# A change to a kernel

A Trainium2 kernel in raw Bass. Each change is traced through the code before it is run; then its result is given, and at the end why.

## The inputs

From the reference program:

~~~python
kernel_name = 'mk_seq_preln_d4_jaxref_r8_82fd76'
~~~

The reference program's inputs, by name, type and shape:

~~~text
L0_attn_x: float32 [2, 1024, 256]
L0_attn_Wq: float32 [256, 256]
L0_attn_bq: float32 [256]
L0_attn_Wk: float32 [256, 256]
L0_attn_bk: float32 [256]
L0_attn_Wv: float32 [256, 256]
L0_attn_bv: float32 [256]
L0_attn_Wo: float32 [256, 256]
L0_attn_bo: float32 [256]
L0_ffn_in_gamma: float32 [256]
L0_ffn_in_beta: float32 [256]
L0_ffn_agg_w: float32 [256, 256]
L0_ffn_agg_b: float32 [256]
L0_ffn_pn_gamma: float32 [256]
L0_ffn_pn_beta: float32 [256]
L0_ffn_d1_w: float32 [256, 1024]
L0_ffn_d1_b: float32 [1024]
L0_ffn_d2_w: float32 [1024, 256]
L0_ffn_d2_b: float32 [256]
L0_ffn_bc_w: float32 [256, 256]
L0_ffn_bc_b: float32 [256]
L0_ffn_gate_w: float32 [256, 256]
L0_ffn_gate_b: float32 [256]
L0_ffn_out_gamma: float32 [256]
L0_ffn_out_beta: float32 [256]
L1_attn_Wq: bfloat16 [4, 256, 256]
L1_attn_bq: bfloat16 [4, 256]
L1_attn_Wk: bfloat16 [4, 256, 256]
L1_attn_bk: bfloat16 [4, 256]
L1_attn_Wv: bfloat16 [4, 256, 256]
L1_attn_bv: bfloat16 [4, 256]
L1_attn_Wo: bfloat16 [4, 256, 256]
L1_attn_bo: bfloat16 [4, 256]
L1_ffn_w_norm: float32 [256]
L1_ffn_w_router: float32 [256, 32]
L1_ffn_w_gate: float32 [32, 256, 176]
L1_ffn_w_up: float32 [32, 256, 176]
L1_ffn_w_down: float32 [32, 176, 256]
L1_ffn_sw_gate: float32 [256, 704]
L1_ffn_sw_up: float32 [256, 704]
L1_ffn_sw_down: float32 [704, 256]
L1_ffn_w_shared_gate: float32 [256, 1]
L2_attn_ln_w: float32 [256]
L2_attn_ln_b: float32 [256]
L2_attn_in_proj_w: float32 [1288, 256]
L2_attn_dt_bias: float32 [8]
L2_attn_A_log: float32 [8]
L2_attn_Dp: float32 [8]
L2_attn_norm_w: float32 [512]
L2_attn_out_proj_w: float32 [256, 512]
L2_attn_fc1_w: float32 [1024, 256]
L2_attn_fc1_b: float32 [1024]
L2_attn_fc2_w: float32 [256, 1024]
L2_attn_fc2_b: float32 [256]
L2_ffn_gate_w: float32 [8, 256]
L2_ffn_expert_gate: float32 [8, 176, 256]
L2_ffn_expert_up: float32 [8, 176, 256]
L2_ffn_expert_down: float32 [8, 256, 176]
L2_ffn_shared_gate: float32 [352, 256]
L2_ffn_shared_up: float32 [352, 256]
L2_ffn_shared_down: float32 [256, 352]
L3_attn_w_qkvz: float32 [8192, 256]
L3_attn_w_ba: float32 [64, 256]
L3_attn_conv_w: float32 [6144, 1, 4]
L3_attn_A_log: float32 [32]
L3_attn_dt_bias: float32 [32]
L3_attn_norm_weight: float32 [64]
L3_attn_w_out: float32 [256, 2048]
L3_ffn_w_gate_up: float32 [2048, 256]
L3_ffn_w_proj: float32 [256, 1024]
~~~

## The kernel

This version passes the check below. Parts that the changes do not touch are left out, as marked.

~~~python
import numpy as np
from contextlib import ExitStack
import concourse.bass as bass
from concourse import mybir
FIRST_STAGE, LAST_STAGE = 0, 7
F32 = mybir.dt.float32
BF16 = mybir.dt.bfloat16
I32 = mybir.dt.int32
U32 = mybir.dt.uint32
ALU = mybir.AluOpType
ACT = mybir.ActivationFunctionType
AX = mybir.AxisListType
P = 128
B, S, H = 2, 1024, 256
# ... lines 15 to 28 left out
        self.ps = es.enter_context(nc.psum_tensor("ps", [P, 8, BANK], F32))
class Phase:
    def __init__(self, core, tag):
        self.core, self.nc, self.tag, self.es, self.sems = core, core.nc, tag, ExitStack(), []
# ... lines 33 to 124 left out
def attention0(core):
    nc, ps, hT, dram = core.nc, core.ps, core.hT, core.dram
    with Phase(core, "a0") as ph:
# ... lines 128 to 202 left out
        def _(pe):
            def project(n):
                f, i, c = pairs[n]
                bank = 2 * (n % 4) if f == 0 else 6
                if f == 0 and n >= 4:
                    pe.wait_ge(rotd, 2 * (n - 4) + 2)
                if f == 1:
                    pe.wait_ge(rotd, 2 * n)
                pe.wait_ge(wload1 if f else wload0, 16)
                for s in range(2):
                    for k in range(KC):
                        last = pe.matmul(ps[:, bank + s, :], wqk[:, f, k, 2 * c + s, :], hT[:, k, i * BANK:(i + 1) * BANK],
                                         start=(k == 0), stop=(k == KC - 1))
                last.then_inc(proj, 1)
# ... lines 217 to 447 left out
def thought0(core):
    nc, ps, hT, dram = core.nc, core.ps, core.hT, core.dram
    with Phase(core, "f0") as ph:
# ... lines 451 to 476 left out
        def _(sp):
            for dst, name in ((cols, "f0_cols"), (agg, "f0_agg"), (gate_w, "f0_gate_w")):
                sp.dma_start(dst[:], dram[name]).then_inc(load_first, 16)
            for dst, name in ((d1, "f0_d1"), (d2, "f0_d2"), (bc, "f0_bc"), (bc_b, "f0_bc_b"), (gate_b, "f0_row_gate_b"), (out_g, "f0_row_g"), (out_b, "f0_row_b")):
                src = dram[name]
                if name.startswith("f0_row"):
                    src = src.broadcast_to([P, H])
# ... lines 484 to 667 left out
    nc, ps, hT, dram = core.nc, core.ps, core.hT, core.dram
# ... lines 669 to 887 left out
EG = 4
DROPPED = float(1 << 20)
def experts1(core):
    nc = core.nc
    with Phase(core, "m1") as outer:
# ... lines 893 to 898 left out
        wgu, wd = outer.sb("wgu", [P, 2, EG, KC, 2 * F1]), outer.sb("wd", [FH1, 2, EG, 2, H])
# ... lines 900 to 903 left out
    ps, hT = core.ps, core.hT
# ... lines 905 to 930 left out
def route1(core, rows_in, wv, gidx, sgu, sd, sgate, wgu, wd):
    nc, ps, hT, dram, x1 = core.nc, core.ps, core.hT, core.dram, core.h
    with Phase(core, "r1") as ph:
        wn, wr = ph.sb("wn", [P, H]), ph.sb("wr", [P, KC, E1 + 1])
        before, base = ph.sb("before", [P, P]), ph.sb("base", [P, E1])
# ... lines 936 to 996 left out
        def _(act):
# ... lines 998 to 1001 left out
            for u in range(NT // 2):
                act.wait_ge(turned, u + 1)
                act.activation(hT[:, :, u * 2 * P:(u + 1) * 2 * P], ps[:, u % 4, :].rearrange("p (k n) -> p k n", k=KC),
                               ACT.Copy).then_inc(hT_ready, 1)
# ... lines 1006 to 1112 left out
def expert_rows1(core, rows_in, rows_out, wgu, wd):
    nc, ps, dram = core.nc, core.ps, core.dram
    with Phase(core, "e1") as ph:
# ... lines 1116 to 1127 left out
        def _(sp):
# ... lines 1129 to 1132 left out
            with sp.Fori(1, NG // 2) as i:
                for s in range(2):
# ... lines 1135 to 1137 left out
                    sp.dma_start(wd[:, s], one(dram["m1_wd"], g, "e k n")).then_inc(loaded[s], 16)
# ... lines 1139 to 1168 left out
        def _(act):
# ... lines 1170 to 1172 left out
            with act.Fori(0, NG // 2) as i:
                for s in range(2):
# ... lines 1175 to 1181 left out
                    act.activation(y[:, s].rearrange("p e n -> p (e n)"), ps[:, 6:8, :].rearrange("p a n -> p (a n)"),
                                   ACT.Copy).then_inc(y_ready, 1)
# ... lines 1184 to 1200 left out
    nc, ps = core.nc, core.ps
# ... lines 1202 to 1276 left out
def affine_norm2(core):
    nc, ps, dram, h = core.nc, core.ps, core.dram, core.h
    with Phase(core, "n2") as ph:
# ... lines 1280 to 1316 left out
        def _(act):
            act.wait_ge(aggr, NT)
            act.activation(std[:], mv[:, :, 1], ACT.Sqrt, bias=core.eps[:, 0:1]).then_inc(std_ready, 1)
            for u in range(NT // 2):
                act.wait_ge(turned, u + 1)
                act.activation(core.hT[:, :, u * 2 * P:(u + 1) * 2 * P],
                               ps[:, u % 4, :].rearrange("p (k n) -> p k n", k=KC), ACT.Copy).then_inc(copied, 1)
# ... lines 1324 to 1334 left out
def scan2(core, y):
    nc, ps, hT, dram = core.nc, core.ps, core.hT, core.dram
    with Phase(core, "c2") as ph:
# ... lines 1338 to 1345 left out
        upto, after = ph.sb("upto", [P, P]), ph.sb("after", [P, P])
# ... lines 1347 to 1406 left out
        def _(pe):
# ... lines 1408 to 1454 left out
            def outputs(n):
                t, s, b = order[n], n % 2, order[n] // NQ
                cols = slice(t * P, (t + 1) * P)
                if n >= 2:
                    pe.wait_ge(st_r, n - 1)
                if n >= 1:
                    pe.wait_ge(inter_r, n)
                for j in range(J2):
                    last = pe.matmul(ps[:, 6, j * KV2 * HD2:(j + 1) * KV2 * HD2], cT[:, j, cols], st[:, b, j, :, :], start=True, stop=True)
                last.then_inc(interp, 1)
                pe.wait_ge(x_r, 2 * n + 2)
                for g in range(KV2):
                    last = pe.matmul(ps[64 * g:64 * g + 64, 7, 0:J2 * HD2], tok[:, t, P + 64 * g:P + 64 * g + 64],
                                     xde[:, s, g * J2 * HD2:(g + 1) * J2 * HD2], start=True, stop=True)
                last.then_inc(upd, 1)
                pe.wait_ge(m_r, n + 1)
                if n >= 1:
                    pe.wait_ge(y_r, n)
                for h in range(NH2):
                    last = pe.matmul(ps[:, 5, h * HD2:(h + 1) * HD2], dec[:, s, h, :], xdt[:, s, h * HD2:(h + 1) * HD2],
                                     start=True, stop=True)
                last.then_inc(intra, 1)
# ... lines 1477 to 1492 left out
        def _(act):
            for t in range(NT):
                act.wait_ge(tokp, t + 1)
                act.activation(tok[:, t, :], ps[:, t % 4, 0:2 * P], ACT.Copy).then_inc(tok_r, 1)
# ... lines 1497 to 1528 left out
            for n, t in enumerate(order):
# ... lines 1530 to 1532 left out
                act.activation(sq[:, n % 2, :], y[:, t, :], ACT.Square, accum_out=ss[:, t:t + 1]).then_inc(ss_r, 1)
            act.wait_ge(ss_r, NT)
            act.activation(std[:], ss[:], ACT.Sqrt, bias=core.eps[:, 0:1], scale=1.0 / DI2).then_inc(sd_r, 1)
            for t in range(NT):
                act.wait_ge(turned, t + 1)
                act.activation(y[:, t, :], ps[:, t % 4, :], ACT.Copy).then_inc(copied, 1)
# ... lines 1539 to 1607 left out
    nc, ps, hT, dram = core.nc, core.ps, core.hT, core.dram
# ... lines 1609 to 1682 left out
def experts2(core):
    nc, ps, hT, dram = core.nc, core.ps, core.hT, core.dram
    NTB = T // BANK
    with Phase(core, "e2") as ph:
        wr = ph.sb("wr", [P, KC, E2])
        wgu, wd = ph.sb("wgu", [P, KC, 2, R2]), ph.sb("wd", [P, RC2, H])
# ... lines 1689 to 1763 left out
        def _(act):
# ... lines 1765 to 1774 left out
            for q in range(4):
                act.wait_ge(turned, q + 1)
                act.activation(wT[:, q * BANK:(q + 1) * BANK], ps[:, 6 + q % 2, :], ACT.Copy).then_inc(wT_r, 1)
# ... lines 1778 to 1826 left out
def layout_experts2(a):
# ... lines 1828 to 1831 left out
    wd = np.zeros((P, RC2, H), np.float32)
# ... lines 1833 to 1841 left out
NH3, DK3, CH3 = 32, 64, 64
PAIRS3 = NH3 // 2
TAPS3 = 4
NC3 = S // CH3
# ... lines 1846 to 1865 left out
def gates3(core, ct, beta, gl, eg, egr, gcs):
    nc, ps, hT, dram = core.nc, core.ps, core.hT, core.dram
    with Phase(core, "b3") as ph:
# ... lines 1869 to 1915 left out
        def _(act):
# ... lines 1917 to 1933 left out
            act.activation(flat(eg), flat(eg), ACT.Copy, scale=-1.0).then_inc(e_r, 1)
            act.wait_ge(e_r, 6)
        @block.vector
        def _(dve):
# ... lines 1938 to 1953 left out
            for b in range(B):
                c.link(dve.tensor_tensor(eg[:, b], eg[:, b], na[:].unsqueeze(2).broadcast_to([P, PAIRS3, NC3]), ALU.mult))
            dve.tensor_scalar(flat(gl), flat(eg), -1.0, None, ALU.mult).then_inc(gl_r, 1)
def heads3(core, ct, beta, gl, eg, egr, gcs):
    nc, ps, hT, dram = core.nc, core.ps, core.hT, core.dram
    with Phase(core, "h3") as ph:
# ... lines 1960 to 1962 left out
        compact = lambda name: ph.sb(name, [P, NC3, HALF])
# ... lines 1964 to 1967 left out
        ka = [ph.sb(f"ka{n}", [P, NC3, 2, HALF]) for n in range(2)]
        vk = core.h[:].rearrange("p t n -> p (t n)").rearrange("p (b c a n) -> p b c a n", b=2, c=NC3, a=2)
        gm, dec, xT, mT, wc, u_, pT, st = (compact(n) for n in ("gm", "dec", "xT", "mT", "wc", "u", "pT", "st"))
        y, xx = ph.sb("y", [P, NC3, DB2]), ph.sb("xx", [P, 2, NC3, DB2])
        qe = [ph.sb(f"qe{b}", [P, NC3, HALF]) for b in range(2)]
        nT, sq = compact("nT"), compact("sq")
        o = ph.sb("o", [P, S])
        ssr, sse, rec, bep, kds, sqv = (ph.sb(n, [P, NC3]) for n in ("ssr", "sse", "rec", "bep", "kds", "sqv"))
        ksq = mT
        rs = sq
        sqo = sq[:].rearrange("p c n -> p (c n)")
# ... lines 1979 to 1981 left out
        xm, xmT = wc_flat[:, 0:2 * DIAG], wc_flat[:, 2 * DIAG:4 * DIAG]
        tmp = ph.sb("tmp", [P, DIAG // 4])
# ... lines 1984 to 1994 stand in the diff
        GC4, HB = NC3 // 4, BANK // 2
        PROJ = (B3, B3 + 1, A3, A3 + 1, B3 + 1, B3)
# ... lines 1997 to 2003 stand in the diff
        grp = lambda g: slice(GC3 * g, GC3 * (g + 1))
        half = lambda g: slice(BANK * g, BANK * (g + 1))
        quarter = lambda r: slice(32 * r, 32 * r + 32)
        side = lambda r: slice(32 * (r % 2), 32 * (r % 2) + 32)
# ... lines 2008 to 2021 left out
        one = lambda r: ct[quarter(r), SUM.start + r // 2 * HALF:SUM.start + r // 2 * HALF + 1].unsqueeze(1).broadcast_to([32, NC3, DB2])
# ... lines 2023 to 2031 left out
        def _(sp):
# ... lines 2033 to 2050 left out
            def step(t, u, f, p):
                n, pr, b = u
                if b == 1:
                    if p:
                        sp.wait_ge(proj, 6 * p[0] + 1)
                    else:
                        sp.wait_ge(y_p, 8 * pr)
# ... lines 2058 to 2069 left out
        def _(pool):
            def gates(f):
                n, pr, b = f
                pool.wait_ge(xm_d, 2 * n)
# ... lines 2074 to 2081 left out
            def last_quarter(f, t=None):
                n = f[0]
                pool.wait_ge(sqa, 2 * t[0] + 2) if t else pool.wait_ge(db_d, 2 * n + 2)
                pool.wait_ge(nt_d, 2 * n + 2)
                pool.tensor_tensor(y[quarter(3), :, :], nT[quarter(3), :, side(3)], one(3), ALU.mult).then_inc(nc3_d, 1)
                pool.wait_ge(nc3_d, n + 1)
            def solve(f):
                n = f[0]
                c = Chain(pool, sub, SUBS * n)
# ... lines 2091 to 2093 left out
                pool.wait_ge(nd_d, n + 1)
# ... lines 2095 to 2103 left out
            def spread(f, p):
                pool.wait_ge(gm_d, 2 * p[0] + 2) if p else pool.wait_ge(xm_d, 2 * f[0] + 2)
                pool.wait_ge(x_d, 2 * f[0] + 2)
                for r in (1, 3):
                    pool.tensor_tensor(xT[quarter(r), :, side(r)], xx[quarter(r), 1, :, :], one(r), ALU.mult).then_inc(xt_d, 1)
                pool.wait_ge(xt_d, 2 * f[0] + 1 + r // 2)
            def squares(t):
                n, pr, b = t
                for g in range(2):
                    pool.wait_ge(qsq_d, 2 * n + 2)
                    pool.wait_ge(sqo_d, 2 * n + 2)
                    pool.tensor_tensor(sqo[:, half(g)], sqo[:, half(g)], qsq[:, b, half(g)], ALU.add).then_inc(sqa, 1)
            def gated(t):
                n, pr, b = t
                for g in range(2):
                    pool.wait_ge(o_d, 2 * n + 2)
                    pool.wait_ge(zv, 2 * n + g + 1)
                    pool.tensor_tensor(o[:, half(g)], o[:, half(g)], zs[:, b, half(g)], ALU.mult).then_inc(rz, 1)
            def sided(f):
                shaped = lambda v: v.rearrange("p (i x c) -> p i x c", x=2, c=DB3)
# ... lines 2124 to 2129 stand in the diff
                pool.tensor_copy(identb[:], core.ident[:]).then_inc(const, 1)
                pool.tensor_copy(notyet[:], ct[:, NOTYET].unsqueeze(1).broadcast_to([P, GC3, HALF])).then_inc(const, 1)
                pool.memset(xT[:], 0.0).then_inc(const, 1)
# ... lines 2133 to 2136 left out
                last_quarter(f)
                solve(f)
                sided(f)
# ... lines 2140 to 2154 stand in the diff
                    gates(p)
                if f:
                    spread(f, p)
            def end(t):
                squares(t)
                gated(t)
            run(start, step, end)
        @block.tensor
        def _(pe):
            pe.wait_ge(const, 3)
            def hold(sem, value):
                pe.wait_ge(sem, value)
                pe.nop(nofuse=True)
# ... lines 2168 to 2171 left out
            def little(n, lhsT, rhs, tiles, some=range(NC3)):
                for c in some:
                    for r, to in tiles:
                        last = pe.matmul(ps[quarter(to), n, c * DB2:(c + 1) * DB2], lhsT(r, c), rhs(r, c), start=True, stop=True,
                                         tile_position=(32 * r, 32 * to))
                return last
            def project(p, m, piece=None):
                n, pr, b = p
                kind, tb = m // 2, m % 2
                if piece in (None, 0):
                    pe.wait_ge((wkload, wqload, wvload)[kind], 16 * pr + 16)
                lo, hi = (0, BANK) if piece is None else (piece // 2 * HB, piece // 2 * HB + HB)
                for k in range(KC) if piece is None else (piece % 2,):
                    last = pe.matmul(ps[:, PROJ[m], lo:hi], w[:, kind, k, :], hT[:, k, b * S + tb * BANK + lo:b * S + tb * BANK + hi],
                                     start=(k == 0), stop=(k == KC - 1))
                if piece in (None, 3):
                    last.then_inc(proj, 1)
# ... lines 2189 to 2195 left out
            def turn(kind, bank):
                for c in range(NC3):
# ... lines 2198 to 2202 left out
            def turn_keys(f):
                hold(cv_d, 9 * f[0] + 3)
                turn(0, B3).then_inc(trk, 1)
            def turn_values(f):
                hold(cv_d, 9 * f[0] + 9)
                turn(2, A3).then_inc(trv, 1)
# ... lines 2209 to 2219 left out
            def decay_upto(f):
                for g in range(2):
                    pe.matmul(ps[:, A3 + g, :], ct[:, SUM], flat(gm[:, grp(g), :]), start=True, stop=True).then_inc(eg_p, 1)
            def key_products(f, g):
                for c in range(GC3 * g, GC3 * (g + 1)):
                    for h in range(2):
                        to = cross(h, c)
                        last = pe.matmul(ps[rows(to), KK[g] + c % 2, c % GC3 // 2 * P:(c % GC3 // 2 + 1) * P], cv[rows(h), 0, c * CH3:(c + 1) * CH3],
                                         cv[rows(h), 0:2, c * CH3:(c + 1) * CH3], start=True, stop=True, tile_position=(64 * h, 64 * to))
                last.then_inc(kk, 1)
            def mean_square(t):
                n = t[0]
                for g in range(2):
                    pe.wait_ge(sqa, 2 * n + g + 1)
                    pe.matmul(ps[:, MEAN[g], :], ct[:, BLK], sqo[:, half(g)], start=True, stop=True).then_inc(ms_p, 1)
            def out_part(t, k, j):
                n, pr, b = t
                if j == 0:
                    pe.wait_ge(woload, 16 * pr + 16)
                    pe.wait_ge(on_d, 2 * n + k // 2 + 1)
                tile = 2 * k + j
                last = pe.matmul(ps[:, POUT[k], j * H:(j + 1) * H], o[:, tile * P:(tile + 1) * P], wo[:], start=True, stop=True)
                if j == 1:
                    last.then_inc(y_p, 1)
            def project_out(t, k):
                for j in range(2):
                    out_part(t, k, j)
            DIAGONAL, FIRST = [(r, r) for r in range(4)], [(0, 0), (2, 2)]
            BELOW, ABOVE = [(0, 1), (2, 3)], [(1, 0), (3, 2)]
            def inverse_y(f, beside=None):
                hold(xd_d, 2 * f[0] + 1)
                for part in range(4):
                    if beside:
                        beside(part)
                    some = range(GC4 * part, GC4 * (part + 1))
                    last = little(YB, lambda r, c: nT[quarter(r), c, side(r)], lambda r, c: xx[quarter(r), 0, c, :], DIAGONAL, some)
                last.then_inc(nx, 1)
            def inverse_z(f, beside=None):
                hold(y_d, f[0] + 1)
                hold(xd_d, 2 * f[0] + 2)
                for part in range(4):
                    if beside:
                        beside(part)
                    some = range(GC4 * part, GC4 * (part + 1))
                    one = little(ZB, lambda r, c: xx[quarter(r), 1, c, :], lambda r, c: y[quarter(r), c, :], FIRST, some)
                    two = turned_z(range(GC4 // 2 * part, GC4 // 2 * (part + 1)))
                one.then_inc(xy, 1)
            def turned_z(some):
                return little(ZTB, lambda r, c: y[quarter(r), c, :], lambda r, c: xx[quarter(r), 1, c, :], DIAGONAL, some)
            def inverse_zt(f, beside=None):
                for part in range(2, 4):
                    if beside:
                        beside(part - 2)
                    last = turned_z(range(GC4 * part, GC4 * (part + 1)))
                last.then_inc(xy, 1)
            def inverse_below(f):
                hold(x_d, 2 * f[0] + 1)
                little(BELOWB, lambda r, c: nT[quarter(r), c, side(r + 1)], lambda r, c: xx[quarter(r), 0, c, :], BELOW).then_inc(nx, 1)
            def inverse_above(f):
                hold(x_d, 2 * f[0] + 2)
                hold(y4_d, 2 * f[0] + 2)
                little(ABOVEB, lambda r, c: y[quarter(r), c, :], lambda r, c: xx[quarter(r), 1, c, :], ABOVE).then_inc(tt, 1)
            def start(f, p):
                for m in range(6):
                    if m in (4, 5):
                        pe.wait_ge(ev, 2 if m == 4 else 1)
# ... lines 2286 to 2298 left out
                pe.wait_ge(at_d, 2)
                for m in range(6):
                    if m == 2:
                        pe.wait_ge(v_ev, 1)
                    if m in (4, 5):
                        pe.wait_ge(ev, 8 if m == 4 else 7)
                    project(p, m)
                hold(ev, 12)
                inverse_y(f)
                inverse_z(f)
                inverse_zt(f)
                inverse_below(f)
                inverse_above(f)
            def key_side(t, u, f, p):
                n, pr, b = u
                def values_and_keys(g):
# ... lines 2315 to 2317 left out
                    last.then_inc(uw_p, 1)
                def key_sums(g):
                    hold(w_d, 2 * n + g + 1)
                    hold(u_d, 2 * n + g + 1)
# ... lines 2322 to 2326 left out
                    last.then_inc(wk, 1)
                if f:
                    hold(ev, 6 * f[0] + 6)
                    hold(x_d, 2 * n + 2)
                    turn_keys(f)
                    hold(y4_d, 2 * n + 2)
                    if t:
                        hold(xa, 4 * n)
                    decay(f)
                hold(xtx, 4 * n + 4)
                hold(xt_d, 2 * n + 2)
                hold(v_ev, n + 1)
                if t:
                    hold(s_d, (NC3 - 1) * n)
                values_and_keys(0)
                if f:
# ... lines 2343 to 2359 stand in the diff
                hold(mt_d, 2 * n + 2)
                hold(pt_d, 2 * n + 2)
            def states(t, u, f, p):
                n, pr, b = u
                def beside(c):
                    if c == 0 and p:
                        project(p, 1)
# ... lines 2367 to 2369 left out
                    if c == 2:
                        if p:
                            pe.wait_ge(ev, 6 * p[0] + 1)
                        elif f:
                            pe.wait_ge(at_d, 2 * f[0] + 2)
                        project_z(u, 0)
                    if c in (3, 4) and p:
                        if t:
                            pe.wait_ge(lnd, 2 * t[0] + c - 2)
                        else:
                            pe.wait_ge(egx, 2 * f[0] + 2)
                        project(p, c - 1)
                    if c == 5 and t:
                        if p:
                            pe.wait_ge(ev, 6 * p[0] + 2)
                        project_out(t, 0)
# ... lines 2386 to 2388 left out
                    if c == 7 and t:
                        pe.wait_ge(xa, 4 * n + 1)
                        project_out(t, 1)
# ... lines 2392 to 2423 stand in the diff
                            own = cross(h, c)
                            last = pe.matmul(ps[rows(h), D3 + c % 2, 0:HALF], ka[b][rows(own), c, 0, :], u_[rows(own), c, :],
# ... lines 2426 to 2428 left out
                    if c % 2 == 1 and c > 1:
                        hold(o_p, NC3 * n + c - 1)
# ... lines 2431 to 2434 left out
                    if c == 0:
                        last.then_inc(o_p, 1)
                    if c % 2 == 1:
                        last.then_inc(loc, 1)
                def across(c):
                    hold(s_d, (NC3 - 1) * n + c)
                    if c % 2 == 1:
                        hold(loc, GC3 * n + c // 2 + 1)
                    if c < NC3 - 1:
# ... lines 2444 to 2450 left out
                    last.then_inc(o_p, 1)
                res = lambda h, c: ps[rows(1 - h), C3 + c % 2, c // 2 * HALF:(c // 2 + 1) * HALF]
                within(0)
                for c in range(NC3):
                    if c >= 1:
                        across(c)
                    if c < NC3 - 1:
                        within(c + 1)
                    beside(c)
            def end(t):
                n = t[0]
                pe.wait_ge(xa, 4 * n + 4)
# ... lines 2463 to 2471 stand in the diff
            unit = lambda n: (n, n // 2, n % 2) if 0 <= n < UNITS3 else None
            start(unit(0), unit(1))
# ... lines 2474 to 2479 left out
        def _(act):
            act.wait_ge(load, 32)
            def projected(p, m):
# ... lines 2483 to 2485 left out
                src = ps[:, PROJ[m], :]
# ... lines 2487 to 2489 left out
                act.activation(raw[:, kind, half(tb)], src, ACT.Copy)
                act.activation(cv[:, kind, half(tb)], src, ACT.Copy, scale=tap(pr, kind, TAPS3 - 1)).then_inc(ev, 1)
            def gate_logits(u, tb):
# ... lines 2493 to 2501 stand in the diff
                act.wait_ge(sse_d, f[0] + 1)
                act.activation(sqv[:], sse[:], ACT.Ln).then_inc(sqv_r, 1)
# ... lines 2504 to 2507 left out
            def decays(f):
                n = f[0]
                act.wait_ge(seg, n + 1)
                for a in range(2):
                    act.activation(parted(dec)[:, a], ps[:, A3 + a, :].rearrange("p (j n) -> p j n", n=HALF), ACT.Exp).then_inc(dec_d, 1)
            def decays_upto(f):
                n, pr, b = f
                for g in range(2):
                    act.wait_ge(eg_p, 2 * n + g + 1)
                    act.activation(flat(qe[b][:, grp(g), :]), ps[:, A3 + g, :], ACT.Exp).then_inc(egx, 1)
            def query_squares(f, h, t=None):
# ... lines 2519 to 2521 left out
                act.wait_ge(cv_d, 9 * n + 6)
                act.activation(qsq[rows(1 - h), b, :], cv[rows(h), 1, :], ACT.Square, scale=QSCALE).then_inc(qsq_d, 1)
# ... lines 2524 to 2530 stand in the diff
                for g in range(2):
                    act.wait_ge(ms_p, 2 * n + g + 1)
                    act.activation(flat(rs[:, grp(g), :]), ps[:, MEAN[g], :], ACT.Ln, bias=ct[:, EPSO]).then_inc(lnd, 1)
            def norms(t):
                n = t[0]
                for g in range(2):
                    act.wait_ge(lnd, 2 * n + g + 1)
                    act.activation(flat(rs[:, grp(g), :]), flat(rs[:, grp(g), :]), ACT.Exp, scale=-0.5).then_inc(rs_d, 1)
            def inverse_pieces(f):
                n = f[0]
                act.preload_act_table(ACT.Exp)
                act.wait_ge(nx, 2 * n + 2)
                act.activation(y[quarter(1), :, :], small(BELOWB)[quarter(1)], ACT.Copy).then_inc(y4_d, 1)
                act.wait_ge(x_d, 2 * n + 2)
                for r in (0, 2):
                    act.activation(xT[quarter(r), :, side(r)], xx[quarter(r), 1, :, :], ACT.Copy).then_inc(xtx, 1)
                act.wait_ge(tt, n + 1)
                act.activation(xT[quarter(0), :, DB2:HALF], small(ABOVEB)[quarter(0)], ACT.Copy, scale=-1.0).then_inc(xtx, 1)
            def start(f, p):
                for m in range(6):
                    projected(f, m)
                key_squares(f)
                decays(f)
                compacted(f)
# ... lines 2555 to 2562 left out
            def step(t, u, f, p):
                n, pr, b = u
                def parts(g):
                    act.wait_ge(uw_p, 2 * n + g + 1)
# ... lines 2567 to 2586 stand in the diff
                    decays_upto(f)
                    query_squares(f, 0, t)
                if p:
# ... lines 2590 to 2606 left out
                gate_logits(u, 1)
                if p:
                    projected(p, 4)
# ... lines 2610 to 2625 stand in the diff
        @block.vector
        def _(dve):
            LINKS = 3
            dve.wait_ge(load, 32)
            def convolve(p, e):
                n, pr, b = p
                kind, back = e // 3, e % 3 + 1
                dve.wait_ge(ev, 6 * n + 2 * kind + 2)
                if back >= 2:
                    dve.wait_ge(cv_d, 9 * n + e)
                d = cv[:, kind, back:S]
                dve.scalar_tensor_tensor(out=d, in0=raw[:, kind, 0:S - back], scalar=tap(pr, kind, TAPS3 - 1 - back), in1=d,
                                         op0=ALU.mult, op1=ALU.add).then_inc(cv_d, 1)
            def keys(f):
                n, pr, b = f
                c = Chain(dve, own, LINKS * n)
                for a in (1, 0):
                    dve.wait_ge(trk, n + 1) if a else dve.wait_ge(ksq_d, 2 * n + 1)
                    dve.tensor_tensor(parted(vk[:, b, :, 1, :])[:, a], turned(B3)[:, a], by_parity(scal(eg, pr, b))[:, a], ALU.mult).then_inc(k_ev, 1)
# ... lines 2645 to 2652 left out
                dve.tensor_tensor(parted(ka[b][:, :, 0, :]), turned(B3), by_parity(kds[:]), ALU.mult).then_inc(k_ev, 1)
            def values(f):
# ... lines 2655 to 2657 left out
                dve.tensor_tensor(parted(vk[:, b, :, 0, :]), turned(A3), by_parity(sqv[:]), ALU.mult).then_inc(v_ev, 1)
            def decayed(f, g):
                n, pr, b = f
                src = wide(KK[g])
                dve.wait_ge(kk, 2 * n + g + 1)
                dve.wait_ge(db_d, 2 * n + g + 1)
                dve.tensor_tensor(parted(nT[:, grp(g), :]), src[:, :, :, 0, :], parted(dec[:, grp(g), :]), ALU.mult).then_inc(nt_d, 1)
            def decayed_pairs(f, g):
# ... lines 2666 to 2674 stand in the diff
            def gather(f):
                n = f[0]
                halves = nq.rearrange("p (i x c) -> p i x c", x=2, c=DB3)
                dve.wait_ge(nq_d, n + 1)
                dve.scalar_tensor_tensor(out=grid(nd), in0=halves[:, :, 0, :], scalar=ct[:, SIDE3.start:SIDE3.start + 1],
                                         in1=halves[:, :, 1, :], op0=ALU.mult, op1=ALU.add).then_inc(nd_d, 1)
# ... lines 2681 to 2686 left out
            def scatter(f, k):
                dve.wait_ge(xm_d, 2 * f[0] + k + 1)
                dve.transpose(blocks(xx[:, k]), (xm, xmT)[k]).then_inc(xd_d, 1)
# ... lines 2690 to 2695 left out
            def add(t, k):
                n, pr, b = t
                dve.wait_ge(y_p, 4 * n + k + 1)
                xs = core.x[:, NQ * b + 2 * k:NQ * b + 2 * k + 2, :]
                dve.tensor_tensor(xs, ps[:, POUT[k], :].rearrange("p (t n) -> p t n", t=2), xs, ALU.add).then_inc(xa, 1)
            def masked(f):
                dve.wait_ge(nx, 2 * f[0] + 1)
                dve.tensor_tensor(y[:], small(YB), ct[:, MLO].unsqueeze(1).broadcast_to([P, NC3, DB2]), ALU.mult).then_inc(y_d, 1)
            def refined(f, k):
                dve.wait_ge(xy, 2 * f[0] + k + 1)
                dve.tensor_tensor(xx[:, k], xx[:, k], small((ZB, ZTB)[k]), ALU.subtract).then_inc(x_d, 1)
            def below(f):
                dve.wait_ge(nx, 2 * f[0] + 2)
                dve.tensor_scalar(y[quarter(3), :, :], small(BELOWB)[quarter(3)], 1.0, None, ALU.mult).then_inc(y4_d, 1)
            def above(f):
                dve.wait_ge(tt, f[0] + 1)
                dve.tensor_scalar(xT[quarter(2), :, DB2:HALF], small(ABOVEB)[quarter(2)], -1.0, None, ALU.mult).then_inc(xtx, 1)
            def start(f, p):
                dve.sem_inc(xa, 4)
                for e in range(9):
                    convolve(f, e)
                keys(f)
                for g in range(2):
                    decayed(f, g)
# ... lines 2720 to 2725 stand in the diff
                    convolve(p, e)
                for k in range(2):
                    scatter(f, k)
                masked(f)
                for k in range(2):
                    refined(f, k)
                below(f)
                above(f)
            def step(t, u, f, p):
                n, pr, b = u
                if f:
# ... lines 2737 to 2752 stand in the diff
                        last = dve.tensor_copy(st[:, 1, :], ps[:, D3, 0:HALF])
                    else:
                        last = dve.scalar_tensor_tensor(out=st[:, q + 1, :], in0=st[:, q, :], scalar=scal(gcs, pr, b)[:, q:q + 1],
                                                        in1=ps[:, D3 + q % 2, 0:HALF], op0=ALU.mult, op1=ALU.add)
# ... lines 2757 to 2785 stand in the diff
                    add(t, 3)
            def end(t):
# ... lines 2788 to 2792 left out
def layout_attention3(a):
# ... lines 2794 to 2804 left out
    same = (r[:, None] // CH3) == (r[None, :] // CH3)
# ... lines 2806 to 2809 left out
    p, q = (r % CH3)[:, None], np.arange(HALF)[None, :]
# ... lines 2811 to 2831 left out
        self.core = core
# ... lines 2833 to 2838 left out
        core.t3_q = core.nc.dram_tensor("t3_q", [P, W3], BF16).ap()
# ... lines 2840 to 2880 left out
def turn3(core, wgu, wp, hp):
    nc, ps = core.nc, core.ps
    NG = NGU3 * H
    PIECES = 3
    with Phase(core, "q3") as ph:
# ... lines 2886 to 2925 left out
        def _(act):
            for u in range(len(turns) // 4):
                kind, i, k = turns[4 * u]
                act.wait_ge(turned, u + 1)
                if kind == 0:
                    act.activation(wgu[:, :, i * P:(i + 2) * P].rearrange("p k (i n) -> p i k n", i=2),
                                   psb[:, u % 4, 0:BANK].rearrange("p (i k n) -> p i k n", i=2, k=KC), ACT.Copy).then_inc(copied, 1)
                else:
                    act.activation(wp[:, k:k + 2, :].rearrange("p k n -> p (k n)"), psb[:, u % 4, 0:BANK],
                                   ACT.Copy).then_inc(copied, 1)
def mlp3(core, wgu, wp, hp):
    nc, ps = core.nc, core.ps
    NTB = T // BANK
    with Phase(core, "g3") as ph:
# ... lines 2940 to 2988 left out
        def _(act):
            def square(n):
# ... lines 2991 to 2994 left out
                act.activation(sq[:, tb % 2, m, :], hid[:, tb % 2, m, :], ACT.Square).then_inc(sq_r, 1)
# ... lines 2996 to 3039 left out
        core = Core(nc, es, dram)
# ... lines 3041 to 3047 left out
def kernel(**inputs):
# ... lines 3049 to 3058 left out
    for name, v in arrays.items():
        sent[f"in_{name}"] = np.ascontiguousarray(v)
        dram[name] = nc.dram_tensor(f"in_{name}", v.shape, _mybir.dt.from_np(v.dtype), kind="ExternalInput").ap()
    dram["out"] = nc.dram_tensor("out_x", (P, NT, H), _mybir.dt.float32, kind="ExternalOutput").ap()
# ... lines 3063 to 3065 left out
~~~

## The check

Each version is built for the chip and then run in the instruction-level simulator with its race detector on. The run must end, and the outputs must be finite and agree with the reference within bounds. A version can fail by a data race, a semaphore race, a deadlock, NaN or inf, wrong values, a read of memory that it has not written, or a refusal by the build. The simulator fills memory that was never written with NaN and refuses most reads of bytes that still belong to an earlier tile. The race detector takes semaphore waits and drains, with what follows from them, as order. Queue order serves between TensorE's matmuls and transposes, except in the row-tile case below; on another engine it does not order a compute instruction's write after an earlier compute instruction's read, whatever the distance. It also counts as data races, when nothing orders them, two engines on one PSUM bank and 32-partition quadrant, reads included; two matmuls from different row tiles of one tiling mode into one bank and quadrant; and two Pool instructions in which different Q7 cores both read or both write the same 16 partitions, the cores being counted from each operand's start partition. A wait on an engine's compute instruction covers its earlier compute instructions. Most reads of SBUF or PSUM bytes last written under another tensor's name are refused, padding included.

## Change 1, to the kernel above

~~~diff
--- before.py
+++ after.py
@@ -1984,11 +1984,11 @@
         grid = lambda v: v.rearrange("p (i c) -> p i c", c=DB3)
         names = ("load", "wkload", "wqload", "wvload", "wzload", "woload", "const", "proj", "ev", "pz", "zv", "cvd", "gmd", "trk", "trv", "ksqd", "own", "ssed",
                  "sqvr", "bepd", "kev", "vev", "seg", "decd", "dbd", "egp", "egx", "qed", "qsqd", "kk", "ntd", "atd",
-                 "ncd", "nc3d", "xtd", "nqd", "ndd", "sub", "xmd", "xdd", "nx", "yd", "y4d", "xy", "xd", "tt", "xtx", "uwp", "wd", "ud", "wk", "mtd", "ptd",
+                 "ncd", "nc2d", "nc3d", "xtd", "nqd", "ndd", "sub", "xmd", "xdd", "nx", "yd", "y4d", "xy", "xd", "tt", "xtx", "uwp", "wd", "ud", "wk", "mtd", "ptd",
                  "sp", "sd", "loc", "op", "od", "sqod", "sqa", "msp", "lnd", "rsd", "rz", "ond", "yp", "xa")
         (load, wkload, wqload, wvload, wzload, woload, const, proj, ev, pz, zv, cv_d, gm_d, trk, trv, ksq_d, own, sse_d,
          sqv_r, bep_d, k_ev, v_ev, seg, dec_d, db_d, eg_p, egx, qe_d, qsq_d, kk, nt_d, at_d,
-         nc_d, nc3_d, xt_d, nq_d, nd_d, sub, xm_d, xd_d, nx, y_d, y4_d, xy, x_d, tt, xtx, uw_p, w_d, u_d, wk, mt_d, pt_d,
+         nc_d, nc2_d, nc3_d, xt_d, nq_d, nd_d, sub, xm_d, xd_d, nx, y_d, y4_d, xy, x_d, tt, xtx, uw_p, w_d, u_d, wk, mt_d, pt_d,
          s_p, s_d, loc, o_p, o_d, sqo_d, sqa, ms_p, lnd, rs_d, rz, on_d, y_p, xa) = (ph.sem(n) for n in names)
         block = ph.block()
         A3, B3, C3, D3 = 0, 2, 4, 6
@@ -1997,7 +1997,7 @@
         GATE = (B3, B3)
         YB, ZB, ZTB, BELOWB, ABOVEB = B3, A3 + 1, B3 + 1, A3 + 1, D3 + 1
         MEAN = (A3, A3 + 1)
-        POUT = (B3 + 1, B3 + 1, A3, A3)
+        POUT = (B3 + 1, B3 + 1, B3 + 1, A3)
         UW = (D3, C3)
         KK = (A3, B3)
         rows = lambda h: slice(64 * h, 64 * h + 64)
@@ -2124,6 +2124,8 @@
                 both = lambda v: v.unsqueeze(2).broadcast_to([P, DB3, 2, DB3])
                 sides = ct[:, SIDE3].unsqueeze(1).unsqueeze(3).broadcast_to([P, DB3, 2, DB3])
                 pool.wait_ge(sub, SUBS * (f[0] + 1))
+                if f[0]:
+                    pool.wait_ge(wk, 2 * f[0])
                 pool.tensor_tensor(shaped(xm), both(grid(xb).rearrange("p i c -> p c i")), sides, ALU.mult).then_inc(xm_d, 1)
                 pool.tensor_tensor(shaped(xmT), both(grid(xb)), sides, ALU.mult).then_inc(xm_d, 1)
             def start(f, p):
@@ -2140,15 +2142,14 @@
                 gates(p)
                 spread(f, p)
             def step(t, u, f, p):
+                if t:
+                    gated(t)
                 if f:
                     scaled(f)
                 if t:
                     squares(t)
                 if f:
                     last_quarter(f, t)
-                if t:
-                    gated(t)
-                if f:
                     solve(f)
                     sided(f)
                 if p:
@@ -2343,17 +2344,16 @@
                     hold(cv_d, 9 * f[0] + 6)
                     hold(dec_d, 2 * f[0] + 2)
                     key_products(f, 0)
+                if f:
+                    hold(k_ev, 3 * f[0] + 3)
+                    key_products(f, 1)
+                    pe.wait_ge(at_d, 2 * f[0] + 1)
+                    decay_upto(f)
                 if t:
                     hold(sqo_d, 2 * n)
                 values_and_keys(1)
-                if f:
-                    hold(k_ev, 3 * f[0] + 3)
-                    key_products(f, 1)
                 key_sums(0)
                 key_sums(1)
-                if f:
-                    pe.wait_ge(at_d, 2 * f[0] + 1)
-                    decay_upto(f)
                 if p:
                     pe.wait_ge(at_d, 2 * f[0] + 2)
                     project(p, 0)
@@ -2392,32 +2392,34 @@
                     if c == 8 and f:
                         hold(ev, 6 * p[0] + 4) if p else hold(lnd, 2 * t[0] + 2)
                         turn_values(f)
-                    if c == 9 and f:
+                    if c == 9 and t:
+                        pe.wait_ge(xa, 4 * n + 2)
+                        project_out(t, 2)
+                    if c == 10 and f:
                         if p:
-                            pe.wait_ge(xa, 4 * n + 2) if t else pe.wait_ge(ev, 6 * p[0] + 2)
+                            pe.wait_ge(xa, 4 * n + 3) if t else pe.wait_ge(ev, 6 * p[0] + 2)
                         hold(zv, 2 * n + 2)
-                        inverse_y(f, (lambda k: project(p, 4, k)) if p else None)
-                    if c == 10 and t:
-                        pe.wait_ge(v_ev, f[0] + 1) if f else pe.wait_ge(lnd, 2 * t[0] + 2)
-                        project_out(t, 2)
-                    if c == 11 and f:
+                        inverse_y(f, (lambda k: project(p, 4, k) if k < 2 else None) if p else None)
+                    if c == 11 and p:
+                        for k in (2, 3):
+                            project(p, 4, k)
+                    if c == 12 and f:
                         hold(v_ev, f[0] + 1)
-                        hold(ev, 6 * p[0] + 5) if p else hold(xa, 4 * n + 2)
-                        inverse_z(f, (lambda k: project(p, 5, k)) if p else None)
-                    if c == 12:
-                        if t:
-                            pe.wait_ge(xa, 4 * n + 3)
-                        if f:
-                            inverse_zt(f, (lambda k: out_part(t, 3, 0) if k == 0 else None) if t else None)
-                        elif t:
-                            out_part(t, 3, 0)
-                    if c == 13:
+                        hold(ev, 6 * p[0] + 5) if p else hold(xa, 4 * n + 3)
+                        inverse_z(f, (lambda k: project(p, 5, k) if k < 3 else None) if p else None)
+                    if c == 13 and f:
+                        inverse_zt(f, (lambda k: project(p, 5, 3) if k == 0 else None) if p else None)
+                    if c == 14:
                         if f:
                             inverse_below(f)
                         if t:
+                            pe.wait_ge(v_ev, f[0] + 1) if f else pe.wait_ge(lnd, 2 * t[0] + 2)
+                            out_part(t, 3, 0)
+                    if c == 15:
+                        if f:
+                            inverse_above(f)
+                        if t:
                             out_part(t, 3, 1)
-                    if c == 14 and f:
-                        inverse_above(f)
                 def within(c):
                     if c < NC3 - 1:
                         for h in range(2):
@@ -2463,9 +2465,9 @@
                 pe.wait_ge(zv, 2 * n + 2)
                 mean_square(t)
                 for k in range(4):
-                    if k in (1, 3):
+                    if k in (1, 2):
                         pe.wait_ge(xa, 4 * n + 4 + k)
-                    if k == 2:
+                    if k == 3:
                         pe.wait_ge(lnd, 2 * n + 2)
                     project_out(t, k)
                 pe.wait_ge(xa, 4 * UNITS3 + 4)
@@ -2493,9 +2495,9 @@
                 n, pr, b = u
                 act.wait_ge(pz, 2 * n + tb + 1)
                 act.activation(zs[:, b, half(tb)], ps[:, GATE[tb], :], ACT.Sigmoid).then_inc(zv, 1)
-            def key_squares(f):
+            def key_squares(f, some=range(2)):
                 n = f[0]
-                for a in range(2):
+                for a in some:
                     act.wait_ge(k_ev, 3 * n + 1) if a else act.wait_ge(trk, n + 1)
                     act.activation(flat(ksq[:])[:, half(a)], ps[:, B3 + a, :], ACT.Square).then_inc(ksq_d, 1)
             def root_logs(f):
@@ -2524,7 +2526,7 @@
             def compacted(f):
                 n, pr, b = f
                 act.wait_ge(nt_d, 2 * n + 2)
-                for r in range(3):
+                for r in range(2):
                     act.activation(y[quarter(r), :, :], nT[quarter(r), :, side(r)], ACT.Copy).then_inc(nc_d, 1)
             def logs(t):
                 n = t[0]
@@ -2567,20 +2569,23 @@
                     act.activation(parted(wc[:, grp(g), :]), wide(UW[g])[:, :, :, 1, :], ACT.Copy).then_inc(w_d, 1)
                     act.activation(parted(u_[:, grp(g), :]), wide(UW[g])[:, :, :, 0, :], ACT.Copy).then_inc(u_d, 1)
                 if t:
-                    outputs(t, 0)
+                    outputs(t)
                 if f:
-                    key_squares(f)
+                    key_squares(f, (0,))
                 if t:
-                    outputs(t, 1)
+                    output_squares(t, 0)
                 if f:
+                    key_squares(f, (1,))
                     decays(f)
+                if t:
+                    output_squares(t, 1)
                 parts(0)
+                if f:
+                    compacted(f)
                 parts(1)
                 if f:
                     act.wait_ge(sse_d, f[0] + 1)
                 for g in range(2):
-                    if f and g == 1:
-                        compacted(f)
                     act.wait_ge(wk, 2 * n + g + 1)
                     act.activation(parted(mT[:, grp(g), :]), wide(UW[g])[:, :, :, 0, :], ACT.Copy).then_inc(mt_d, 1)
                 if f:
@@ -2610,16 +2615,19 @@
                     projected(p, 5)
                 if f:
                     inverse_pieces(f)
-            def outputs(t, a):
-                n = t[0]
-                chunks = lambda v, a: v.rearrange("p (j a n) -> p a j n", a=2, n=CH3)[:, a]
-                act.wait_ge(o_p, NC3 * n + NC3)
-                src = ps[:, C3 + a, :].rearrange("p (j n) -> p j n", n=CH3)
-                act.activation(chunks(o[:], a), src, ACT.Copy).then_inc(o_d, 1)
-                act.activation(chunks(sqo, a), src, ACT.Square).then_inc(sqo_d, 1)
+            outs = lambda a: ps[:, C3 + a, :].rearrange("p (j n) -> p j n", n=CH3)
+            chunks = lambda v, a: v.rearrange("p (j a n) -> p a j n", a=2, n=CH3)[:, a]
+            def outputs(t):
+                for a in range(2):
+                    act.wait_ge(o_p, NC3 * t[0] + NC3)
+                    act.activation(chunks(o[:], a), outs(a), ACT.Copy).then_inc(o_d, 1)
+            def output_squares(t, a):
+                act.wait_ge(o_p, NC3 * t[0] + NC3)
+                act.activation(chunks(sqo, a), outs(a), ACT.Square).then_inc(sqo_d, 1)
             def end(t):
-                outputs(t, 0)
-                outputs(t, 1)
+                outputs(t)
+                for a in range(2):
+                    output_squares(t, a)
                 logs(t)
                 norms(t)
             run(start, step, end)
@@ -2666,9 +2674,13 @@
                 n, pr, b = f
                 src = wide(KK[g])
                 dve.tensor_tensor(parted(ka[b][:, grp(g), 1, :]), src[:, :, :, 1, :], parted(dec[:, grp(g), :]), ALU.mult).then_inc(at_d, 1)
+            def third_quarter(f):
+                dve.wait_ge(nt_d, 2 * f[0] + 2)
+                dve.tensor_copy(y[quarter(2), :, :], nT[quarter(2), :, side(2)]).then_inc(nc2_d, 1)
             def diagonals(f):
                 n = f[0]
-                dve.wait_ge(nc_d, 3 * (n + 1))
+                dve.wait_ge(nc_d, 2 * (n + 1))
+                dve.wait_ge(nc2_d, n + 1)
                 dve.wait_ge(nc3_d, n + 1)
                 dve.wait_ge(eg_p, 2 * (n + 1))
                 dve.transpose(nq, blocks(y[:])).then_inc(nq_d, 1)
@@ -2720,6 +2732,7 @@
                     decayed_pairs(f, g)
                 decayed_queries(f)
                 values(f)
+                third_quarter(f)
                 diagonals(f)
                 gather(f)
                 for e in range(6):
@@ -2737,16 +2750,15 @@
                     keys(f)
                     decayed(f, 0)
                     decayed_pairs(f, 0)
-                    convolve(f, 6)
                     decayed(f, 1)
                     decayed_pairs(f, 1)
+                    third_quarter(f)
+                    diagonals(f)
+                    gather(f)
                 for g in range(2):
                     dve.wait_ge(mt_d, 2 * n + g + 1)
                     dve.wait_ge(qe_d, 2 * n + g + 1)
                     dve.tensor_tensor(parted(pT[:, grp(g), :]), wide(UW[g])[:, :, :, 1, :], parted(qe[b][:, grp(g), :]), ALU.add).then_inc(pt_d, 1)
-                if f:
-                    diagonals(f)
-                    gather(f)
                 for q in range(NC3 - 1):
                     dve.wait_ge(s_p, (NC3 - 1) * n + q + 1)
                     if q == 0:
@@ -2757,29 +2769,25 @@
                     last.then_inc(s_d, 1)
                     if f and q == 0:
                         decayed_queries(f)
-                    if f and q in (1, 2):
-                        convolve(f, q + 6)
+                    if f and q in (1, 2, 3):
+                        convolve(f, q + 5)
                     if t and q in (4, 5):
                         gate(t, q - 4)
-                    if t and q == 6:
-                        add(t, 0)
-                    if t and q == 8:
-                        add(t, 1)
+                    if t and q in (6, 8, 10):
+                        add(t, (q - 6) // 2)
                     if f and q == 8:
                         for k in range(2):
                             scatter(f, k)
                     if f and q == 9:
                         values(f)
-                    if f and q == 10:
+                    if f and q == 11:
                         masked(f)
-                    if t and q == 11:
-                        add(t, 2)
-                    if f and q in (12, 13):
-                        refined(f, q - 12)
+                    if f and q in (13, 14):
+                        refined(f, q - 13)
                     if f and q == 14:
                         below(f)
-                    if p and q in (3, 5, 6, 9, 10, 12):
-                        convolve(p, (3, 5, 6, 9, 10, 12).index(q))
+                    if p and q in (5, 6, 7, 10, 11, 12):
+                        convolve(p, (5, 6, 7, 10, 11, 12).index(q))
                 if f:
                     above(f)
                 if t:
~~~

### Trace

1. Hunks in order.
 - `nc2d`/`nc2_d`: one new semaphore.
 - `POUT` becomes (B3+1, B3+1, B3+1, A3), that is banks 3, 3, 3, 0.
 - Pool `sided`: new wait `wk, 2*f[0]` before `xm`, `xmT` are written.
 - Pool `step`: `gated(t)` moves first.
 - PE `key_side`: `key_products(f, 1)` and `decay_upto` move ahead of `values_and_keys(1)`.
 - PE `beside`: `project_out(t,2)` at c=9, `inverse_y` at 10, rest of `project(p,4)` at 11, `inverse_z` at 12, `inverse_zt` at 13, `inverse_below` and `out_part(t,3,0)` at 14, `inverse_above` and `out_part(t,3,1)` at 15.
 - PE `end`: waits for k = 1, 2, 3.
 - ACT: `key_squares` split, `compacted` has two quarters, `outputs` split from `output_squares`, `compacted` placed between `parts(0)` and `parts(1)`.
 - DVE: `third_quarter`, `diagonals` waits, early `diagonals`/`gather`, shifted slots in the q loop.

2. Does the new quarter split leave `y` whole? ACT writes quarters 0 and 1 (`nc_d` gains 2 per unit), DVE writes quarter 2 (`nc2_d` 1), Pool writes quarter 3 (`nc3_d` 1). `diagonals` waits 2(n+1), n+1, n+1. `start` calls `third_quarter` before `diagonals` as well. The copy's operands are both SBUF on DVE. The counts agree.

3. Can the moved front part of the step deadlock? Take u=1, t=0, f=2. `key_products(f, 1)` holds `k_ev` 9, from DVE `keys`. The lines of `keys` between its incs are left out. In the passing kernel, however, this hold already preceded `key_sums`, and ACT's root logs came after `mT`, which needs `wk`; so `k_ev` 9 cannot depend on those logs. `keys` needs `trk` and `ksq_d`; ACT gives the latter after `outputs` and `output_squares(t,0)`, whose only wait is `o_p`. `compacted` waits `nt_d` 6, which needs `kk` 6, now issued before `values_and_keys(1)`, so `parts(1)` follows. `values_and_keys(1)` holds `sqo_d` 2, and ACT does `output_squares(t,1)` before `parts(0)`. DVE `diagonals` waits `eg_p` 6: `decay_upto` waits `at_d` 5 only, from `decayed_pairs(f,0)`, which is already issued. Pool `gated` waits `o_d` 2 and old `zv`; `squares` waits `sqo_d` 2; `last_quarter` waits `sqa` 2. No cycle appears.

4. Are banks 0 to 3 respected in the front part? `decay_upto` writes banks 0 and 1 after `at_d, 2*f[0]+1`, the last printed read of KK[0]. `key_products(f,1)` writes banks 2 and 3 after the third `k_ev`, the last `turned(B3)` read by DVE. ACT's squares of B3 precede `dec_d, 2*f[0]+2` on its FIFO, and `dec_d` is held earlier. These close.

5. Bank 3 in the loop, with n=1: `project_out(t,0)` at c=5 is read by `add(t,0)` at q=6. The c=7 write waits `xa` 5. `add(t,1)` runs at q=8, and c=9 waits `xa` 6. `add(t,2)` runs at q=10, and c=10 waits `xa` 7 before `project(p,4)` writes bank 3. `across(10)` is issued before `beside(10)`, so q=10 is reached, and its `y_p` comes from c=9. Closed, without a cycle.

6. `project(p,4)` runs pieces 0 and 1 at c=10 and pieces 2 and 3 at c=11. `project(p,5)` runs 0 to 2 in `inverse_z` and 3 in `inverse_zt`. Each half's start piece is followed by its second piece, with no other write to that bank between. The Trainium skill's PSUM page says a start flag clears bits but not data, so the finished first half survives piece 2's clear. Bank 2 is free for `project(p,5)` after `hold(y_d)`; bank 3 is free for ZTB after `hold(ev, 6*p[0]+5)`. Closed.

7. The inverse chain: `masked` at q=11 needs `nx` from c=10. `refined` at 13 and 14 needs c=12 and c=13. `below` at q=14 needs c=14, whose `inverse_below` holds `x_d` 2f+1 from q=13. `across(15)` needs only q=14's `s_d`, issued before `below`. `inverse_above` at c=15 writes bank 7 after `x_d` 2f+2, past q=13's read of bank 7. `out_part(t,3,0)` writes bank 0 after `v_ev`. All ordered.

8. Does the later `out_part` still finish with SBUF `o` before `o` is rewritten? Reader: `last = pe.matmul(ps[:, POUT[k], j * H:(j + 1) * H], o[:, tile * P:(tile + 1) * P], ...)`; for k=3, j=1 it reads `o[:, 896:1024]`. Writer: the next step's ACT `outputs(t)`, `act.activation(chunks(o[:], a), outs(a), ACT.Copy)`, over alternate 64-column chunks; a=0 and a=1 together cover all 1024 columns. Its only wait is `act.wait_ge(o_p, NC3 * t[0] + NC3)`.

9. Numbers for step n=1 (t=0): the loop runs `across(c)`, `within(c+1)`, `beside(c)`. At c=15, `across(15)` ends with `last.then_inc(o_p, 1)`, raising `o_p` to 32, the sixteenth increment for unit 1. Only then does `beside(15)` issue `inverse_above(f)` and `out_part(t, 3, 1)`. In step n=2, ACT runs `outputs((1,..))`, waiting `o_p` >= 16+16 = 32, already met before the PE read. Formerly this read stood at c=13, ahead of `across(15)`, so the same wait covered it.

10. Does another ACT wait cover the read? ACT ends step 1 with `projected(p,5)` and `inverse_pieces(f)`. The latest PE event there is `act.wait_ge(tt, n + 1)`, incremented by `inverse_above`, which is issued before `out_part(t,3,1)`. Step 2's ACT body only defines `parts` before calling `outputs(t)`. The increment following the read is `y_p`, consumed by DVE `add(t,3)`; its `xa` is awaited by PE in the next `key_side`, and no ACT wait before `outputs` follows from it. ACT has waits on DVE's `x_d` 2f+2, but that increment comes at q=14, before `add(t,3)`. Nothing orders ACT's write after PE's read.

11. Remaining places. `gated(t)` moved first multiplies `o` after `o_d` 2n+2, which covers both copies; `gate` is later on `rz`. `sided`'s wait on `wk` 2(n+1) is met by `key_sums(1)` of u, which does not wait for Pool's `sided`. In `end`, k=1 and k=2 wait for the two earlier adds and k=3 writes bank 0 after `lnd`. The aliasing of `nq` lies in left-out lines and is not judged.

12. Ranking: the write-after-read on `o` between PE `out_part(t,3,1)` and the following ACT `outputs` is unordered on every schedule from step 2 on, and the detector needs no unlucky timing. Deadlock and bank conflicts were not found in the printed lines. The forecast is a data race on `o`.

Verdict before the run: it fails with a data race (chance of passing: 5 in 100).

### Result

The version failed with a data race.

~~~text
RaceCondition: Single-core race (core 0)
WRITE(h3_o) without proper synchronization with prior op READ(h3_o) which is PE instruction #7486, but this WRITE is only synchronized with PE instructions through #7485.
Prior Instruction I-20533 :  PE Matmult out=[dt.float32@ps_set+256:[[4096, 128], [1, 256]]] in=[dt.float32@h3_wo_set:[[256, 128], [1, 256]], dt.float32@h3_o_set+896:[[1024, 128], [1, 128]]] start_tensor_calc=True stop_tensor_calc=True tile_size=(128, 128) tile_position=(0, 0)  update:S[h3_yp]++1
Current Instruction I-41176 : ACT Activation wait:S[h3_op]>=32 out=[dt.float32@h3_o_set:[[1024, 128], [128, 8], [1, 64]]] in=[dt.float32@ps_set+2048:[[4096, 128], [1, 512]], 0, 1, 0] func=ActivationFunctionType.Copy  update:S[h3_od]++1
~~~

## Trying a fix

Steps 8 to 10 found it: PE #7486 is `out_part(t, 3, 1)` reading `h3_o` at 896; ACT I-41176 writes under `h3_op` >= 32, reaching only #7485. The repair must make `outputs` wait for that read's `y_p`, 4 per earlier unit.

~~~diff
--- before.py
+++ after.py
@@ -2619,4 +2619,5 @@
             chunks = lambda v, a: v.rearrange("p (j a n) -> p a j n", a=2, n=CH3)[:, a]
             def outputs(t):
+                act.wait_ge(y_p, 4 * t[0])
                 for a in range(2):
                     act.wait_ge(o_p, NC3 * t[0] + NC3)
~~~

Before unit n is copied into `o`, `y_p` of 4n means that all four output products of every earlier unit have finished, the last included; `end` is covered too. PE issues those products before the next step's holds on ACT, so no cycle should arise, and later `y_p` increments follow the counted ones. The remaining risk is a second fault in later steps or the tail, hidden by this stop, perhaps through left-out aliases. Chance of passing: 80 in 100.

The patched version passed the check.

The patched version passed, so the check found no second fault behind the race. The `o_p` wait itself reaches only `across(15)`; PE #7485 is the last matmul of `inverse_above`, which ACT's earlier `tt` wait covers. The added wait cures the fault: both copies of `outputs` write columns that the last product reads, so each needs it. For unit 0 the count is 0 and it holds nothing back. What is given up is the overlap of the copies, and of the ACT work queued behind them, with that last read; every line of the change stays. The patched version was not run on a chip.

## Why change 1 failed

The rule is in the checker's statement: a wait on an engine's compute instruction covers its earlier compute instructions, not later ones, and queue order covers nothing between PE and ACT. In the passing kernel `out_part(t, 3, 1)` stood at c=13, before `across(15)`, so the `o_p` wait covered its read.

The Trainium skill's architecture page calls unsynchronised concurrent access a real hazard, so a chip could read overwritten `o`.

The trace in hindsight. The forecast was right, and steps 8 to 10 decided it. A false statement off the path is step 7's "needs only q=14's `s_d`". `across(15)` also executes `hold(loc, GC3 * n + c // 2 + 1)`, a wait on PE's own increments, because 15 is odd; `within(15)` makes the last of those increments and is issued before it, so the order found in step 7 still stands. The patched version's pass settles step 3's deadlock question and the bank checks of steps 4 to 7 for the simulator. Step 3's account of `keys` rested partly on left-out lines, as it said; step 11 left `nq` open, and the pass closes that for the simulator too.

To carry over. When a compute reader is moved later in an engine's stream, recheck each later overwrite of its operand on another engine: a wait before that write must follow, directly or through waits on other engines, from the completion of the reader, or of a compute instruction or an explicit drain after it on its engine.
